# A change to a kernel

A Trainium2 kernel in raw Bass. Each change is traced through the code before it is run; then its result is given, and at the end why.

## The inputs

From the reference program:

~~~python
kernel_name = 'mk_gnn_ffn_d1_gnn_r8_6fe119'
~~~

The reference program's inputs, by name, type and shape:

~~~text
x: float32 [6250, 256]
src: int32 [200000]
dst: int32 [200000]
edge_attr_2: float32 [200000, 2]
L0_gnn_W_forward: float32 [64, 256]
L0_gnn_W_reverse: float32 [64, 256]
L0_gnn_attn_forward: float32 [1, 4, 64]
L0_ffn_gate_w: float32 [256, 16]
L0_ffn_gate_b: float32 [16]
L0_ffn_w1: float32 [16, 256, 512]
L0_ffn_b1: float32 [16, 512]
L0_ffn_w2: float32 [16, 512, 256]
L0_ffn_b2: float32 [16, 256]
L0_ffn_gamma: float32 [256]
L0_ffn_beta: float32 [256]
~~~

## The kernel

This version passes the check below. Parts that the changes do not touch are left out, as marked.

~~~python
from contextlib import ExitStack
import concourse.bass as bass
from concourse import mybir
F32 = mybir.dt.float32
BF16 = mybir.dt.bfloat16
I32 = mybir.dt.int32
U32 = mybir.dt.uint32
ALU = mybir.AluOpType
ACT = mybir.ActivationFunctionType
AX = mybir.AxisListType
ds = bass.ds
P = 128
N = 6250
D = 256
HD = 64
HEADS = 4
NT = -(-N // P)
NP = NT * P
LAST = N - (NT - 1) * P
U = 7
NG = NT // U
assert NG * U == NT and NG % 2 == 1
EDGES = 200000
K = 8
CHUNK = K * P
RING = 4
# ... lines 27 to 29 left out
W = 16
# ... lines 31 to 39 left out
ROW = 2 * COLS
NCB = NCH // 2
assert NCB <= P and UB <= P and UB * 7 == NU
E = 16
F = 512
KC = D // P
# ... lines 46 to 59 stand in the diff
def after(eng, sem, count):
    if isinstance(count, int) and count <= 0:
        return
    eng.wait_ge(sem, count)
def settle(eng, turns):
    eng.sem_inc(turns, 1)
def reuse(u, depth, unroll):
    d = 1
    while ((u - d) % unroll) % depth != u % depth:
        d += 1
    return d
# ... lines 71 to 75 left out
def alternate(eng, step):
    step(0, 0, 0)
    step(1, 1, 0)
    with eng.Fori(1, NG // 2) as k:
        for v in range(2):
            step(k * 2 + v, v, k)
    step(NG - 1, 0, NG // 2)
def build(nc, x, src, dst, attr, w_fwd, w_rev, w_fwd_t, w_rev_t, attn_t, gate_w, gate_b,
          w1, b1, w2, b2, gamma, beta, out):
# ... lines 85 to 91 stand in the diff
                return ctx.enter_context(nc.sbuf_tensor(name, shape, dt))
            def ps(name, shape, dt=F32):
                return ctx.enter_context(nc.psum_tensor(name, shape, dt))
            def sem(name):
                return ctx.enter_context(nc.semaphore(name))
            return sb, ps, sem
        sb, _, sem = tensors(whole)
        ident = sb("ident", [P, P])
        ones = sb("ones", [P, P])
# ... lines 101 to 107 stand in the diff
        more_turns = sb("more_turns", [1, 1], I32)
        run_end = sb("run_end", [1, E], I32)
        pad_row = sb("pad_row", [P, XROW])
        sent = [sem("rows_sent0"), sem("rows_sent1")]
        shared = sb("shared", [P, max(HEADS * (NP + W), E * FC * D)])
        w2_sb = shared[:, 0:E * FC * D].rearrange("p (e c d) -> p e c d", e=E, c=FC)
        w2_loaded = sem("second_weights_loaded")
# ... lines 115 to 122 left out
def stage_edges(nc, tensors, g):
    x, src, dst, attr, table, dispatched = (g[n] for n in ("x", "src", "dst", "attr", "table", "dispatched"))
    ident, ones, eps, iota_w, token_rows, acc, run_max, neg_shift = (
        g[n] for n in ("ident", "ones", "eps", "iota_w", "token_rows", "acc", "run_max", "neg_shift"))
    with ExitStack() as edges:
# ... lines 128 to 132 left out
        before = esb("before", [1, NCH], I32)
        behind = esb("behind", [P, NU])
        index = esb("index", [P, RING, K], I32)
        rows = esb("rows", [P, RING, K, ROW])
# ... lines 137 to 143 left out
        with ExitStack() as ctx:
            sb, ps, sem = tensors(ctx)
# ... lines 146 to 149 left out
            stats = sb("stats", [P, U, 6])
            mv = sb("mv", [P, U, 2])
            rstd = sb("rstd", [P, U])
            xn = sb("xn", [P, U, D])
# ... lines 154 to 256 left out
                    def step(i, v, k):
                        for u in range(U):
                            copy(i * U + u, u)
                            if u:
                                table_copy(i * U + u - 1, u - 1, i, v, k)
                            if u == U - 3 and not (isinstance(i, int) and i == NG - 1):
                                act.wait_ge(s_xn, (i + 1) * U)
                                deviation(i + 1)
                        table_copy(i * U + U - 1, U - 1, i, v, k)
                        act.wait_ge(s_tabc, (i + 1) * U)
                        act.dma_start(tv[i] if isinstance(i, int) else
                                      tv[ds(i, 1)].rearrange("g p u c -> (g p) u c"), tab[:, v, :, :])\
                           .then_inc(s_stored[v], 16)
# ... lines 270 to 296 left out
                    def step(i):
                        for u in range(U):
                            transpose(i * U + u, u)
                            if u:
                                product(i * U + u - 1, u - 1)
                        product(i * U + U - 1, U - 1)
# ... lines 303 to 336 left out
                    def link(ins):
                        done[0] += 1
                        ins.then_inc(s_chain, 1)
                        dve.wait_ge(s_chain, done[0])
# ... lines 341 to 449 left out
        with ExitStack() as ctx:
# ... lines 451 to 509 left out
            with nc.Block() as block:
                @block.sync
                def _(sp):
                    def step(c, s, it, _):
                        after(sp, gathered[s], 16 * K * it)
                        sp.dma_start(index[:, s, :], src[c] if isinstance(c, int)
                                     else src[ds(c, 1)].rearrange("a p k -> (a p) k")).then_inc(index_ready[s], 16)
# ... lines 517 to 519 left out
                    def step(c, s, it, _):
                        pool.wait_ge(index_ready[s], 16 * (it + 1))
                        after(pool, rows_used, c - RING + 1)
                        after(pool, rev_part, c - RING + 1)
                        settle(pool, turns)
                        gather(pool, s)
# ... lines 526 to 548 left out
                    def step(c, s, it, loaded):
                        v = s % 2
                        pe.wait_ge(msg_ready, c + 1)
                        pe.wait_ge(val_ready, c + 1)
                        after(pe, added, UPC * (c - 1))
                        sum_units(pe, p_win[:, v, :], v, hot_ex[:, v, :, :, :], UPC).then_inc(summed, 1)
                        with pe.If(loaded[s] > EXTRA - 1):
                            ahead, = load(pe, before[:, ds(c, 1)], NCH * (MAXWIN + 1))
                            with pe.Fori(0, loaded[s] >> 13) as j:
                                pe.wait_ge(x_hot, ahead + j + 1)
                                sum_units(pe, p_x[:, :], v, hot_ex_x[:, :, :, :], 1).then_inc(x_summed, 1)
                            pe.nop()
                    chunks(pe, begin, step)
                @block.vector
                def _(dve):
# ... lines 564 to 650 left out
                    dve.tensor_copy(iota_p, iota_w[:, :]).then_inc(s_iota, 1)
# ... lines 652 to 660 stand in the diff
    GB = 4
    GROUPS = [(0, GB), (GB, U)]
    with ExitStack() as ctx:
        sb, ps, sem = tensors(ctx)
# ... lines 665 to 670 left out
        eps_b = sb("eps_b", [P, HEADS])
# ... lines 672 to 678 stand in the diff
        nmr = sb("nmr3", [P, U])
        xn = sb("xn3", [P, 2, U, XROW])
        xt = sb("xt3", [P, 2, KC, P])
# ... lines 682 to 688 stand in the diff
        ones_b = sb("ones_b", [P, P], BF16)
        iota_e = sb("iota_e", [P, E])
        iota_m = sb("iota_m", [P, NT])
# ... lines 692 to 698 left out
        restart = sb("restart", [P, E, 1 + G])
# ... lines 700 to 706 stand in the diff
        ends = sb("ends", [P, E])
# ... lines 708 to 714 stand in the diff
        p_n = ps("p_n", [P, 2, 256])
# ... lines 716 to 728 left out
        s_x1 = sem("residual_added")
# ... lines 730 to 733 left out
        s_nm = sem("normalised3")
# ... lines 735 to 742 left out
        s_pre = sem("counts_summed")
# ... lines 744 to 757 stand in the diff
            return isinstance(i, int) and i == NG - 1
        def first(i):
            return isinstance(i, int) and i == 0
        with nc.Block() as block:
            @block.sync
# ... lines 763 to 779 stand in the diff
                    rows = nc.values_load_multi_w_load_instructions(
                        run_end[:, e:e + 4], engines=[sp.engine], min_val=0, max_val=SLOTS - P)[1]
# ... lines 782 to 789 stand in the diff
                pool.memset(earlier[:, :], 1.0).then_inc(s_c2, 1)
                pool.memset(pad_expert[:, :], float(E)).then_inc(s_c2, 1)
# ... lines 792 to 798 stand in the diff
                    pool.iota(tile[:, :], pattern=[[by, n]], base=0, channel_multiplier=rows,
                              allow_small_or_imprecise_dtypes=True).then_inc(s_c, 1)
                pool.iota(total[:, :, 0], pattern=[[CAP, E]], base=0, channel_multiplier=0,
                          allow_small_or_imprecise_dtypes=True).then_inc(s_c, 1)
                pool.wait_ge(s_c2, 4)
                pool.affine_select(out=earlier[:, :], in_=earlier[:, :], compare_op=ALU.is_gt, fill=0.0,
                                   base=0, pattern=[[1, P]], channel_multiplier=-1).then_inc(s_c, 1)
                for pad in (pad_expert, pad_far):
                    pool.affine_select(out=pad[:, :], in_=pad[:, :], compare_op=ALU.is_ge, fill=0.0,
                                       base=-LAST, pattern=[[0, 1]], channel_multiplier=1).then_inc(s_c, 1)
                pool.memset(restart[:, :, 0:1], 0.0).then_inc(s_c, 1)
                def step(i, v, k):
                    if not first(i):
                        dispatch(i - 1, 1 - v)
                def dispatch(i, v):
                    pool.wait_ge(s_nm, (i + 1) * U)
# ... lines 815 to 824 left out
            def _(act):
                act.wait_ge(s_top, 1)
                act.activation(eps4[:, :], top4[:, :], ACT.Exp, bias=neg_shift[0:HEADS, 0:1]).then_inc(s_eps, 1)
                def stage(i):
                    for u in range(U):
                        t = i * U + u
                        after(act, s_gt, t - reuse(u, GB, U) + 1)
                        act.activation(staged[:, u % GB, :, :], acc[:, :, ds(t * P, P)], ACT.Copy).then_inc(s_st, 1)
                def totals(i):
                    act.wait_ge(s_pre, i + 1)
                    after(act, s_slot, STEPS * i)
                    act.activation(total[:, :, 1:1 + G], p_n[:, 1, 0:E * G].rearrange("p (e g) -> p e g", g=G),
                                   ACT.Copy).then_inc(s_tot, 1)
                def step(i, v, k):
                    if not first(i):
                        totals(i - 1)
# ... lines 841 to 850 stand in the diff
                        act.wait_ge(s_xt, t + 1)
                        after(act, s_l, t - reuse(u, 2, U) + 1)
# ... lines 853 to 857 left out
                def deviation(i):
                    act.wait_ge(s_mv, i + 1)
                    act.activation(rstd[:, :], mv[:, :, 1], ACT.Sqrt, bias=eps[:, 0:1]).then_inc(s_sd, 1)
                stage(0)
                deviation(0)
                alternate(act, step)
                totals(NG - 1)
                act.wait_ge(s_st, NT)
# ... lines 866 to 873 stand in the diff
                pe.transpose(p_s[0:HEADS, 0:P], head_max[:, :], ident[:, :]).then_inc(s_hmt, 1)
# ... lines 875 to 878 left out
                pe.wait_ge(s_c, CONSTANTS)
# ... lines 880 to 923 left out
            def _(dve):
# ... lines 925 to 932 left out
                done = [0]
                def link(ins):
                    done[0] += 1
                    ins.then_inc(s_chain, 1)
                    dve.wait_ge(s_chain, done[0])
                link(dve.tensor_copy(eps_b[:, :], p_s[:, P:P + HEADS]))
                dve.wait_ge(s_in, 32)
                dve.wait_ge(s_c, CONSTANTS)
                def attention(i, v, k):
                    for q, (a, b) in enumerate(GROUPS):
# ... lines 943 to 948 left out
                        dve.reciprocal(inv[:, a:b, :], inv[:, a:b, :]).then_inc(s_den, 1)
                        dve.wait_ge(s_den, i * 4 + 2 * q + 2)
                        for u in range(a, b):
                            t = i * U + u
                            after(dve, s_x1, t - U + 1)
                            dve.tensor_tensor(attn[:, u, :].rearrange("p (h f) -> p h f", h=HEADS),
# ... lines 955 to 966 stand in the diff
                    def next_step(ins):
# ... lines 968 to 986 left out
                def best_two(i, v, k):
# ... lines 988 to 997 left out
                    settle(dve, turns)
                    for u in range(U):
# ... lines 1000 to 1006 stand in the diff
                        link(dve.tensor_scalar(top_g[:, U - 1, :], top_g[:, U - 1, :], pad_expert[:, 0:1], None,
                                               ALU.add))
                    dve.tensor_tensor(takes[:, :, :],
                                      top_g[:, :, :].rearrange("p u k -> p (u k)").unsqueeze(1)
                                      .broadcast_to([P, E, G]),
# ... lines 1012 to 1025 stand in the diff
                    settle(dve, turns)
                    for u in range(U):
                        last = dve.bn_aggr(mv[:, u, :], stats[:, u, :])
                    last.then_inc(s_mv, 1)
                def inverse(i):
                    dve.wait_ge(s_sd, i + 1)
                    dve.reciprocal(rstd[:, :], rstd[:, :]).then_inc(s_rc, 1)
                    dve.wait_ge(s_rc, 2 * i + 1)
                    dve.scalar_tensor_tensor(out=nmr[:, :], in0=mv[:, :, 0], scalar=-1.0, in1=rstd[:, :],
                                             op0=ALU.mult, op1=ALU.mult).then_inc(s_rc, 1)
                def step(i, v, k):
                    if not first(i):
                        slots(i - 1, 1 - v)
                    if not final(i):
                        attention(i + 1, 1 - v, k + v)
                        statistics(i + 1, 1 - v)
                    best_two(i, v, k)
                    if not final(i):
                        inverse(i + 1)
                attention(0, 0, 0)
                statistics(0, 0)
# ... lines 1047 to 1057 stand in the diff
                link(dve.tensor_reduce(ntile[:, :], many[:, :, :], AX.X, ALU.add))
                link(dve.tensor_tensor_scan(ends[:, :], ones[:, 0:E], ntile[:, :], 0.0, ALU.mult, ALU.add))
# ... lines 1060 to 1074 left out
                link(dve.tensor_reduce(turns_f[:, :], turn_f[:, :], AX.X, ALU.add))
                link(dve.tensor_scalar(turns_f[:, :], turns_f[:, :], -2.0, None, ALU.add))
# ... lines 1077 to 1096 stand in the diff
        hid_t = sb("hid_t", [P, 2, FC, P])
        b2_t = sb("b2_t", [P, R5, D])
        ys = sb("ys", [P, R5, D])
        p_x = ps("p_x4", [P, 2, 512])
        p_h = ps("p_h", [P, 2, 2, 512])
        p_y = ps("p_y", [P, 2, 512])
        turns = sem("pool_turns4")
        s_b1 = sem("hidden_biases")
        s_second = sem("second_known")
        s_xs = [sem(f"xs_loaded{u}") for u in range(R5)]
# ... lines 1107 to 1112 left out
        s_w1 = [sem(f"first_weights_loaded{u}") for u in range(R5)]
# ... lines 1114 to 1119 stand in the diff
                                                             min_val=LEAST - 2, max_val=NJ // R5 - 2)[1]
            for r in range(R5):
                step(r, r, 0, False)
            with eng.Fori(1, more + 1) as i:
                for r in range(R5):
                    step(i * R5 + r, r, i, False)
            end = nc.s_assert_within(more + 1, LEAST - 1, NJ // R5 - 1)
            for r in range(R5):
                step(end * R5 + r, r, end, True)
            return more + 2
# ... lines 1130 to 1134 left out
        with nc.Block() as block:
            @block.gpsimd
            def _(pool):
                def step(j, r, i, last):
                    pool.wait_ge(s_bi, j + 1)
                    pool.wait_ge(s_ys, j + 1)
                    settle(pool, turns)
                    pool.indirect_dma_start(
# ... lines 1143 to 1151 stand in the diff
                state = {}
                def fetch(j, r, e, row):
                    after(sp, s_h, j - R5 + 1)
                    sp.dma_start(w1_r[:, r, :, :], g["w1"][ds(e, 1)].rearrange("a (c p) f -> (a p) c f", p=P))\
# ... lines 1156 to 1161 stand in the diff
                                 .partition_broadcast(P)).then_inc(s_b2[r], 16)
                def step(j, r, i, last):
                    if behind(r, last, AHEAD):
                        return
                    if r == 0:
                        state["e"] = load(sp, expert_of_tile, i, AHEAD, 1 if last else R5)
                        state["row"] = load(sp, row_of_tile, i, AHEAD, 1 if last else R5, E * CAP)
                    fetch(j + AHEAD, (r + AHEAD) % R5, state["e"][r], state["row"][r])
                for v in range(2):
                    sp.wait_ge(sent[v], 16 * 2 * U * ((NG + 1 - v) // 2))
# ... lines 1172 to 1177 left out
            def _(act):
                def rows_t(j, u):
                    act.wait_ge(s_t, j + 1)
# ... lines 1181 to 1186 stand in the diff
                    for c in range(FC // 2):
                        last = act.activation(hid_t[:, u, c, :], p_h[:, u, 0, c * P:(c + 1) * P], ACT.Relu,
                                              bias=b1_sb[:, ds(e * FC + c, 1)])
                    last.then_inc(s_r, 1)
                state = {}
# ... lines 1192 to 1201 stand in the diff
                turns_of(act, step)
            @block.tensor
            def _(pe):
                def rows_t(j, r, i):
                    pe.wait_ge(s_xs[r % R5], 16 * (i + r // R5 + 1))
# ... lines 1207 to 1235 left out
                def step(j, r, i, last):
                    u = r % 2
                    if r == 0:
                        experts[0] = load(pe, expert_of_tile, i, 0, R5)
                    if not behind(r, last, 1):
                        first_layer(j + 1, 1 - u, r + 1, i)
                    if not behind(r, last, 2):
                        rows_t(j + 2, r + 2, i)
                    second_layer(j, u, experts[0][r])
                turns_of(pe, step)
            @block.vector
            def _(dve):
# ... lines 1248 to 1255 left out
                def step(j, r, i, last):
                    if r == 0:
                        state["e"] = load(dve, expert_of_tile, i, 0, R5)
# ... lines 1259 to 1312 stand in the diff
                    return rows[t * P:(t + n - 1) * P + real, :].rearrange("(u p) d -> p u d", p=real)
                return rows.rearrange("(g u p) d -> g p u d", p=P, u=U)[ds(i, 1)].rearrange("g p u d -> (g p) u d")
            @block.sync
# ... lines 1316 to 1342 stand in the diff
                sp.wait_ge(s_out[0], 16 * (last_k + 2))
# ... lines 1344 to 1407 stand in the diff
                    settle(dve, turns)
# ... lines 1409 to 1425 stand in the diff
    return rows[:, ds(t, 1), at:at + n].rearrange("p a d -> p (a d)")
# ... lines 1427 to 1465 left out
~~~

## The check

Each version is built for the chip and then run in the instruction-level simulator with its race detector on. The run must end, and the outputs must be finite and agree with the reference within bounds. A version can fail by a data race, a semaphore race, a deadlock, NaN or inf, wrong values, a read of memory that it has not written, or a refusal by the build. The simulator fills memory that was never written with NaN and refuses most reads of bytes that still belong to an earlier tile. The race detector takes semaphore waits and drains, with what follows from them, as order. Queue order serves between TensorE's matmuls and transposes, except in the row-tile case below; on another engine it does not order a compute instruction's write after an earlier compute instruction's read, whatever the distance. It also counts as data races, when nothing orders them, two engines on one PSUM bank and 32-partition quadrant, reads included; two matmuls from different row tiles of one tiling mode into one bank and quadrant; and two Pool instructions in which different Q7 cores both read or both write the same 16 partitions, the cores being counted from each operand's start partition. A wait on an engine's compute instruction covers its earlier compute instructions. Most reads of SBUF or PSUM bytes last written under another tensor's name are refused, padding included.

## Change 1, to the kernel above

~~~diff
--- before.py
+++ after.py
@@ -46,14 +46,14 @@
 FC = F // P
 R5 = 4
 LEAST = -(-2 * N // P // R5)
-assert LEAST >= 3
+assert LEAST >= 6 and NT == 2 * (LEAST - 4) + NT % (LEAST - 4)
 NJ = (2 * N + E * (P - 1)) // P + 1
 NJ += -NJ % R5
 CAP = -(-(N + P) // P) * P
 SLOTS = E * CAP + P
-XROW = D + 2
+XROW = D + 3
 STEPS = 5
-CONSTANTS = 13
+CONSTANTS = 14
 FAR = 1.0e6
 LN_EPS = 1e-5
 HEADROOM = 40.0
@@ -85,7 +85,6 @@
     table = nc.dram_tensor("node_table", (NP, ROW), F32).ap()
     dispatched = nc.dram_tensor("dispatched", (SLOTS, XROW), F32).ap()
     expert_rows = nc.dram_tensor("expert_rows", (2 * NP, D), F32).ap()
-    residual = nc.dram_tensor("residual", (NP, D), F32).ap()
     with ExitStack() as whole:
         def tensors(ctx):
             def sb(name, shape, dt=F32):
@@ -101,7 +100,6 @@
         eps = sb("eps", [P, 1])
         iota_w = sb("iota_w", [P, W])
         token_rows = sb("token_rows", [P, NT, D])
-        top_w = sb("top_w", [P, NT, 2])
         expert_f = sb("expert_f", [P, NJ])
         expert_of_tile = sb("expert_of_tile", [1, NJ], I32)
         row_of_tile = sb("row_of_tile", [1, NJ], I32)
@@ -652,9 +650,9 @@
                     chunks(dve, begin, step)
                     finish(NCH - 1, RING - 1)
 def stage_nodes(nc, tensors, g):
-    token_rows, top_w, expert_f, expert_of_tile, row_of_tile, more_turns, run_end, pad_row, residual, dispatched = (
-        g[n] for n in ("token_rows", "top_w", "expert_f", "expert_of_tile", "row_of_tile", "more_turns", "run_end",
-                       "pad_row", "residual", "dispatched"))
+    token_rows, expert_f, expert_of_tile, row_of_tile, more_turns, run_end, pad_row, dispatched = (
+        g[n] for n in ("token_rows", "expert_f", "expert_of_tile", "row_of_tile", "more_turns", "run_end",
+                       "pad_row", "dispatched"))
     ident, ones, eps, acc, run_max, neg_shift, sent = (
         g[n] for n in ("ident", "ones", "eps", "acc", "run_max", "neg_shift", "sent"))
     G = 2 * U
@@ -672,7 +670,6 @@
         inv = sb("inv", [P, U, HEADS])
         staged = sb("staged", [MSG, GB, HEADS, P])
         attn = sb("attn", [P, U, D])
-        x1 = sb("x1", [P, 2, U, D])
         stats = sb("stats3", [P, U, 6])
         mv = sb("mv3", [P, U, 2])
         rstd = sb("rstd3", [P, U])
@@ -682,7 +679,6 @@
         logits = sb("logits", [P, U, E])
         best = sb("best", [P, U, 8])
         best_i = sb("best_i", [P, U, 8], U32)
-        top_v = sb("top_v", [P, NT, 2])
         top_g = sb("top_g", [P, U, 2])
         token = sb("token", [P, U])
         earlier = sb("earlier", [P, P], BF16)
@@ -700,7 +696,7 @@
         place = sb("place", [P, E, G])
         slot_f = sb("slot_f", [P, G])
         slot_i = sb("slot_i", [P, 2, G], I32)
-        spare = x1[:, :, :, :].rearrange("p v u d -> p (v u d)")
+        spare = sb("spare", [P, E * NT + (2 + E) * NJ])
         many = spare[:, 0:E * NT].rearrange("p (e t) -> p e t", e=E)
         start, row_f = (spare[:, E * NT + m * NJ:E * NT + (m + 1) * NJ] for m in range(2))
         ntile = sb("ntile", [P, E])
@@ -708,7 +704,6 @@
         cmp = spare[:, E * NT + 2 * NJ:E * NT + (2 + E) * NJ].rearrange("p (j e) -> p j e", e=E)
         turn_f = sb("turn_f", [P, NJ // R5])
         turns_f = sb("turns_f", [P, 1])
-        gap = sb("gap", [P, NT])
         p_g = ps("p_g", [P, GB, 512])
         p_t = ps("p_t", [P, 2, 512])
         p_l = ps("p_l", [P, 512])
@@ -744,14 +739,10 @@
         s_tot = sem("totals_copied")
         s_slot = sem("slot_steps")
         s_ready = sem("slots_ready")
-        s_out = [sem("residual_stored0"), sem("residual_stored1")]
-        s_kept = [sem("rows_kept0"), sem("rows_kept1")]
         s_c = sem("constants3")
         s_c2 = sem("constants3_chain")
         s_run = sem("run_ends_ready")
         s_pad = sem("padding_written")
-        s_gap = sem("logit_gap")
-        s_exp = sem("second_exp")
         turns = sem("dve_turns3")
         pool_turns = sem("pool_turns3")
         def final(i):
@@ -763,17 +754,6 @@
             def _(sp):
                 sp.dma_start(gate_w[:, :, :], g["gate_w"].rearrange("(c p) e -> p c e", p=P)).then_inc(s_in, 16)
                 sp.dma_start(gate_b[:, :], g["gate_b"].partition_broadcast(P)).then_inc(s_in, 16)
-                rv = residual.rearrange("(g u p) d -> g p u d", p=P, u=U)
-                def step(i, v, k):
-                    sp.wait_ge(s_x1, (i + 1) * U)
-                    sp.dma_start(rv[i] if isinstance(i, int) else
-                                 rv[ds(i, 1)].rearrange("g p u d -> (g p) u d"), x1[:, v, :, :])\
-                      .then_inc(s_out[v], 16)
-                    sp.wait_ge(s_nm, (i + 1) * U)
-                    sp.dma_start(token_rows[:, ds(i * U, U), :], xn[:, v, :, 0:D]).then_inc(s_kept[v], 16)
-                alternate(sp, step)
-                for v in range(2):
-                    sp.wait_ge(s_out[v], 16 * ((NG + 1 - v) // 2))
                 sp.wait_ge(s_run, 1)
                 sp.wait_ge(s_c, CONSTANTS)
                 for e in range(0, E, 4):
@@ -782,8 +762,6 @@
                     for row in rows:
                         sp.dma_start(dispatched[ds(row, P), :], pad_row[:, :]).then_inc(s_pad, 16)
                 sp.dma_start(dispatched[E * CAP:SLOTS, :], pad_row[:, :]).then_inc(s_pad, 16)
-                for v in range(2):
-                    sp.wait_ge(s_kept[v], 16 * ((NG + 1 - v) // 2))
                 sp.wait_ge(s_pad, 16 * (E + 1))
             @block.gpsimd
             def _(pool):
@@ -792,7 +770,8 @@
                 pool.memset(pad_far[:, :], FAR).then_inc(s_c2, 1)
                 pool.memset(restart[:, :, :], 1.0).then_inc(s_c2, 1)
                 pool.memset(pad_row[:, 0:D], 0.0).then_inc(s_c, 1)
-                pool.memset(pad_row[:, D:XROW], FAR).then_inc(s_c, 1)
+                pool.memset(pad_row[:, D:D + 2], FAR).then_inc(s_c, 1)
+                pool.memset(pad_row[:, D + 2:XROW], 0.0).then_inc(s_c, 1)
                 pool.memset(ones_b[:, :], 1.0).then_inc(s_c, 1)
                 for tile, n, by, rows in ((iota_e, E, 1, 0), (iota_m, NT, P, 0), (iota_j, NJ, 1, 0),
                                           (region, E, CAP, 0), (token, U, P, 1)):
@@ -841,10 +820,9 @@
                     if not final(i):
                         stage(i + 1)
                     act.wait_ge(s_rc, 2 * i + 2)
-                    after(act, s_kept[v], 16 * k)
                     after(act, sent[v], 16 * G * k)
                     for u in range(U):
-                        act.activation(xn[:, v, u, 0:D], x1[:, v, u, :], ACT.Identity,
+                        act.activation(xn[:, v, u, 0:D], tile_row(token_rows, i * U + u), ACT.Identity,
                                        bias=nmr[:, u:u + 1], scale=rstd[:, u:u + 1]).then_inc(s_nm, 1)
                     for u in range(U):
                         t = i * U + u
@@ -866,8 +844,6 @@
                 for e in range(E):
                     act.dma_start(g["w2_sb"][:, e, :, :], g["w2"][e].rearrange("(c p) d -> p c d", p=P))\
                        .then_inc(g["w2_loaded"], 16)
-                act.wait_ge(s_gap, 1)
-                act.activation(gap[:, :], gap[:, :], ACT.Exp).then_inc(s_exp, 1)
             @block.tensor
             def _(pe):
                 pe.wait_ge(s_hm, 1)
@@ -955,12 +931,10 @@
                                               sums[:, u - a, :, 0:HD],
                                               inv[:, u, :].unsqueeze(2).broadcast_to([P, HEADS, HD]), ALU.mult)\
                                .then_inc(s_attn, 1)
-                    after(dve, s_nm, (i - 1) * U)
-                    after(dve, s_out[v], 16 * k)
                     for u in range(U):
                         t = i * U + u
                         dve.wait_ge(s_attn, t + 1)
-                        dve.tensor_tensor(x1[:, v, u, :], attn[:, u, :], tile_row(token_rows, t), ALU.add)\
+                        dve.tensor_tensor(tile_row(token_rows, t), attn[:, u, :], tile_row(token_rows, t), ALU.add)\
                            .then_inc(s_x1, 1)
                 def slots(i, v):
                     n = [0]
@@ -1000,7 +974,6 @@
                         last = dve.max_index(best_i[:, u, :], best[:, u, :], logits[:, u, :])
                     last.then_inc(s_besti, 1)
                     dve.wait_ge(s_besti, i + 1)
-                    dve.tensor_copy(top_v[:, ds(i * U, U), :], best[:, :, 0:2])
                     dve.tensor_copy(top_g[:, :, :], best_i[:, :, 0:2]).then_inc(s_top2, 1)
                     dve.wait_ge(s_top2, 2 * i + 1)
                     if final(i):
@@ -1012,14 +985,16 @@
                                       iota_e[:, :].unsqueeze(2).broadcast_to([P, E, G]), ALU.is_equal)\
                        .then_inc(s_take, 1)
                     after(dve, sent[v], 16 * G * k)
+                    dve.tensor_tensor(xn[:, v, :, D + 2], best[:, :, 1], best[:, :, 0], ALU.subtract)
                     dve.tensor_copy(xn[:, v, :, D + 1], top_g[:, :, 1])
                     dve.tensor_copy(xn[:, v, :, D], token[:, :]).then_inc(s_top2, 1)
                     dve.wait_ge(s_top2, 2 * i + 2)
                     dve.tensor_scalar(token[:, :], token[:, :], float(U * P), None, ALU.add)
                 def statistics(i, v):
+                    dve.wait_ge(s_x1, (i + 1) * U)
+                    settle(dve, turns)
                     for u in range(U):
-                        dve.wait_ge(s_x1, i * U + u + 1)
-                        last = dve.bn_stats(stats[:, u, :], x1[:, v, u, :])
+                        last = dve.bn_stats(stats[:, u, :], tile_row(token_rows, i * U + u))
                     last.then_inc(s_bn, 1)
                     dve.wait_ge(s_bn, i + 1)
                     after(dve, s_nm, i * U)
@@ -1047,11 +1022,7 @@
                 inverse(0)
                 alternate(dve, step)
                 slots(NG - 1, 0)
-                dve.tensor_tensor(gap[:, :], top_v[:, :, 1], top_v[:, :, 0], ALU.subtract).then_inc(s_gap, 1)
                 dve.tensor_copy(run_end[:, :], total[0:1, :, 0]).then_inc(s_run, 1)
-                for v in range(2):
-                    dve.wait_ge(s_out[v], 16 * ((NG + 1 - v) // 2))
-                dve.wait_ge(s_nm, NT)
                 link(dve.tensor_tensor(region[:, :], total[:, :, 0], region[:, :], ALU.subtract))
                 link(dve.tensor_tensor(many[:, :, :], region[:, :].unsqueeze(2).broadcast_to([P, E, NT]),
                                        iota_m[:, :].unsqueeze(1).broadcast_to([P, E, NT]), ALU.is_gt))
@@ -1077,20 +1048,23 @@
                 dve.tensor_copy(more_turns[:, :], turns_f[0:1, :])
                 dve.tensor_copy(expert_of_tile[:, :], expert_f[0:1, :])
                 dve.tensor_copy(row_of_tile[:, :], row_f[0:1, :])
-                dve.wait_ge(s_exp, 1)
-                link(dve.tensor_scalar(top_w[:, :, 1], gap[:, :], 1.0, None, ALU.add))
-                link(dve.reciprocal(top_w[:, :, 0], top_w[:, :, 1]))
-                link(dve.tensor_tensor(top_w[:, :, 1], gap[:, :], top_w[:, :, 0], ALU.mult))
 def stage_experts(nc, tensors, g):
-    token_rows, top_w, expert_of_tile, row_of_tile, more_turns, expert_f, sent = (
-        g[n] for n in ("token_rows", "top_w", "expert_of_tile", "row_of_tile", "more_turns", "expert_f", "sent"))
-    ident, eps, dispatched, expert_rows, residual, w2_sb, w2_loaded = (
-        g[n] for n in ("ident", "eps", "dispatched", "expert_rows", "residual", "w2_sb", "w2_loaded"))
+    token_rows, expert_of_tile, row_of_tile, more_turns, expert_f, sent = (
+        g[n] for n in ("token_rows", "expert_of_tile", "row_of_tile", "more_turns", "expert_f", "sent"))
+    ident, eps, dispatched, expert_rows, w2_sb, w2_loaded = (
+        g[n] for n in ("ident", "eps", "dispatched", "expert_rows", "w2_sb", "w2_loaded"))
     with ExitStack() as ctx:
         sb, ps, sem = tensors(ctx)
         w1_r = sb("w1_ring", [P, R5, KC, F])
         b1_sb = sb("b1_sb", [P, E * FC])
         second = sb("second", [P, R5])
+        is_first = sb("is_first", [P, R5])
+        odds = sb("odds", [P, R5])
+        first_w = sb("first_w", [P, R5])
+        change = sb("change", [P, R5])
+        weight = sb("weight", [P, R5])
+        own = sb("own", [P, 2, D])
+        beta = sb("beta", [P, D])
         back = sb("back", [P, R5, 1], I32)
         xs = sb("xs", [P, R5, XROW])
         xt = sb("xt4", [P, 2, KC, P])
@@ -1114,6 +1088,13 @@
         s_y = sem("result_summed")
         s_ys = sem("result_ready")
         s_bi = sem("back_index_ready")
+        s_first = sem("first_known")
+        s_own = sem("own_row_ready")
+        s_sum = sem("bias_added")
+        s_odds = sem("odds_ready")
+        s_weight = sem("weight_steps")
+        s_beta = sem("beta_loaded")
+        s_xb = sem("beta_added")
         s_gone = [sem(f"result_scattered{u}") for u in range(R5)]
         def turns_of(eng, step):
             more, = nc.values_load_multi_w_load_instructions(more_turns[:, :], engines=[eng.engine],
@@ -1143,9 +1124,31 @@
                         out=expert_rows, out_offset=bass.IndirectOffsetOnAxis(ap=back[:, r, :], axis=0),
                         in_=ys[:, r, :], in_offset=None, bounds_check=2 * NP - 1, oob_is_err=False)\
                         .then_inc(s_gone[r], 16)
-                n = turns_of(pool, step)
+                def with_beta(t):
+                    pool.tensor_tensor(tile_row(token_rows, t), tile_row(token_rows, t), beta[:, :], ALU.add)\
+                        .then_inc(s_xb, 1)
+                more, = nc.values_load_multi_w_load_instructions(more_turns[:, :], engines=[pool.engine],
+                                                                 min_val=LEAST - 2, max_val=NJ // R5 - 2)[1]
+                for r in range(R5):
+                    step(r, r, 0, False)
+                pool.wait_ge(s_beta, 16)
+                for t in range(NT % (LEAST - 4)):
+                    with_beta(t)
+                with pool.Fori(1, LEAST - 3) as i:
+                    for r in range(R5):
+                        step(i * R5 + r, r, i, False)
+                        if r % 2:
+                            with_beta(i * 2 + (NT % (LEAST - 4)) - 2 + r // 2)
+                with pool.Fori(LEAST - 3, more + 1) as i:
+                    for r in range(R5):
+                        step(i * R5 + r, r, i, False)
+                end = nc.s_assert_within(more + 1, LEAST - 1, NJ // R5 - 1)
+                for r in range(R5):
+                    step(end * R5 + r, r, end, True)
+                n = more + 2
                 for r in range(R5):
                     pool.wait_ge(s_gone[r], n * 16)
+                pool.wait_ge(s_xb, NT)
             @block.sync
             def _(sp):
                 AHEAD = R5 - 1
@@ -1156,6 +1159,7 @@
                         .then_inc(s_w1[r], 16)
                     after(sp, s_t, j - R5 + 1)
                     after(sp, s_bi, j - R5 + 1)
+                    after(sp, s_own, j - R5 + 1)
                     sp.dma_start(xs[:, r, :], dispatched[ds(row, P), :]).then_inc(s_xs[r], 16)
                     after(sp, s_ys, j - R5 + 1)
                     sp.dma_start(b2_t[:, r, :], g["b2"][ds(e, 1), :].rearrange("a d -> (a d)")
@@ -1181,6 +1185,10 @@
                     after(act, s_h, j - 1)
                     act.activation(xt[:, u, :, :], p_x[:, u, 0:D].rearrange("p (c n) -> p c n", c=KC), ACT.Copy)\
                        .then_inc(s_tc, 1)
+                def odds_of(j, r, i):
+                    act.wait_ge(s_xs[r], 16 * (i + 1))
+                    after(act, s_weight, 4 * (j - R5) + 4)
+                    act.activation(odds[:, r:r + 1], xs[:, r, D + 2:D + 3], ACT.Exp).then_inc(s_odds, 1)
                 def relu(j, u, e):
                     act.wait_ge(s_h, j + 1)
                     after(act, s_y, j - 1)
@@ -1192,10 +1200,18 @@
                 def step(j, r, i, last):
                     if r == 0:
                         state["e"] = load(act, expert_of_tile, i, 0, R5)
+                    odds_of(j, r, i)
                     relu(j, r % 2, state["e"][r])
                     if not behind(r, last, 2):
                         rows_t(j + 2, r % 2)
+                    own_row(j, r)
+                def own_row(j, r):
+                    act.wait_ge(s_first, j + 1)
+                    after(act, s_ys, j - 1)
+                    act.activation(own[:, r % 2, :], xs[:, r, 0:D], ACT.Copy, scale=is_first[:, r:r + 1])\
+                       .then_inc(s_own, 1)
                 act.dma_start(b1_sb[:, :], g["b1"]).then_inc(s_b1, 16)
+                act.dma_start(beta[:, :], g["beta"].partition_broadcast(P)).then_inc(s_beta, 16)
                 rows_t(0, 0)
                 rows_t(1, 1)
                 act.wait_ge(s_b1, 16)
@@ -1259,54 +1275,70 @@
                     relu(j, r % 2, state["e"][r])
                     after(dve, s_gone[r], 16 * i)
                     dve.wait_ge(s_xs[r], 16 * (i + 1))
-                    dve.tensor_tensor(second[:, r:r + 1], xs[:, r, D + 1:XROW], expert_f[:, ds(j, 1)], ALU.is_equal)\
+                    dve.tensor_tensor(second[:, r:r + 1], xs[:, r, D + 1:D + 2], expert_f[:, ds(j, 1)], ALU.is_equal)\
                        .then_inc(s_second, 1)
                     dve.wait_ge(s_second, j + 1)
+                    dve.tensor_scalar(is_first[:, r:r + 1], second[:, r:r + 1], -1.0, 1.0, ALU.mult, ALU.add)\
+                       .then_inc(s_first, 1)
                     dve.scalar_tensor_tensor(out=back[:, r, :], in0=second[:, r:r + 1], scalar=float(NP),
                                              in1=xs[:, r, D:D + 1], op0=ALU.mult, op1=ALU.add).then_inc(s_bi, 1)
+                    dve.wait_ge(s_odds, j + 1)
+                    dve.tensor_scalar(first_w[:, r:r + 1], odds[:, r:r + 1], 1.0, None, ALU.add).then_inc(s_weight, 1)
+                    dve.scalar_tensor_tensor(out=change[:, r:r + 1], in0=odds[:, r:r + 1], scalar=1.0,
+                                             in1=second[:, r:r + 1], op0=ALU.subtract, op1=ALU.mult)\
+                       .then_inc(s_weight, 1)
+                    dve.wait_ge(s_weight, 4 * j + 2)
+                    dve.reciprocal(first_w[:, r:r + 1], first_w[:, r:r + 1]).then_inc(s_weight, 1)
+                    dve.wait_ge(s_weight, 4 * j + 3)
+                    dve.scalar_tensor_tensor(out=weight[:, r:r + 1], in0=change[:, r:r + 1], scalar=1.0,
+                                             in1=first_w[:, r:r + 1], op0=ALU.add, op1=ALU.mult).then_inc(s_weight, 1)
                     dve.wait_ge(s_y, j + 1)
                     dve.wait_ge(s_b2[r], 16 * (i + 1))
-                    dve.tensor_tensor(ys[:, r, :], p_y[:, r % 2, 0:D], b2_t[:, r, :], ALU.add).then_inc(s_ys, 1)
+                    dve.tensor_tensor(p_y[:, r % 2, 0:D], p_y[:, r % 2, 0:D], b2_t[:, r, :], ALU.add)\
+                       .then_inc(s_sum, 1)
+                    dve.wait_ge(s_sum, j + 1)
+                    dve.wait_ge(s_weight, 4 * j + 4)
+                    dve.wait_ge(s_own, j + 1)
+                    dve.scalar_tensor_tensor(out=ys[:, r, :], in0=p_y[:, r % 2, 0:D], scalar=weight[:, r:r + 1],
+                                             in1=own[:, r % 2, :], op0=ALU.mult, op1=ALU.add).then_inc(s_ys, 1)
                 dve.wait_ge(s_b1, 16)
                 turns_of(dve, step)
     with ExitStack() as ctx:
         sb, ps, sem = tensors(ctx)
         gamma = sb("gamma", [P, D])
-        y0, y1 = (g["shared"][:, m * 2 * U * D:(m + 1) * 2 * U * D].rearrange("p (v u d) -> p v u d", v=2, u=U)
-                  for m in range(2))
-        beta = sb("beta", [P, D])
-        res = sb("res", [P, 2, U, D])
-        mix = sb("mix", [P, 2, U, D])
-        norm = sb("norm", [P, 2, U, D])
-        done = g["shared"][:, 4 * U * D:6 * U * D].rearrange("p (v u d) -> p v u d", v=2, u=U)
+        y0, y1, out_rows = (g["shared"][:, m * 2 * U * D:(m + 1) * 2 * U * D]
+                            .rearrange("p (v u d) -> p v u d", v=2, u=U) for m in range(3))
         stats = sb("stats5", [P, U, 6])
         mv = sb("mv5", [P, U, 2])
         rstd = sb("rstd5", [P, U])
         nmr = sb("nmr5", [P, U])
-        s_g = sem("gamma_beta_loaded")
-        s_rb = sem("beta_added")
+        ON_POOL = 4
+        RN = 4
+        p_y1 = ps("p_y1", [P, U - ON_POOL, 512])
+        p_norm = ps("p_norm", [P, RN, 512])
+        s_g = sem("gamma_loaded")
         s_y0 = [sem(f"first_rows_loaded{v}") for v in range(2)]
         s_y1 = [sem(f"second_rows_loaded{v}") for v in range(2)]
-        s_res = [sem(f"residual_loaded{v}") for v in range(2)]
-        s_m0 = sem("first_choice_added")
-        s_m1 = sem("second_choice_added")
+        s_yc = sem("second_row_in_psum")
+        s_zd = sem("rows_added_dve")
+        s_zp = sem("rows_added_pool")
         s_bn = sem("stats_ready5")
         s_mv = sem("mean_var_ready5")
         s_sd = sem("deviation_ready5")
         s_rc = sem("rstd_ready5")
         s_nm = sem("normalised5")
         s_gm = sem("gamma_applied")
-        s_pgm = sem("gamma_applied_pool")
         s_f = sem("final_ready")
         s_out = [sem(f"final_stored{v}") for v in range(2)]
         turns = sem("dve_turns5")
-        ON_DVE = 5
         last_k = NG // 2
         with nc.Block() as block:
             def tiles(i):
                 return [(0, U, P)] if not final(i) else [(0, U - 1, P), (U - 1, 1, LAST)]
             def final(i):
                 return isinstance(i, int) and i == NG - 1
+            def loads(i, k):
+                return 16 * (k + 1) if not final(i) else 16 * (k + 2)
             def dram(rows, i, u, n, real):
                 if isinstance(i, int):
                     t = i * U + u
@@ -1316,27 +1348,21 @@
             def _(sp):
                 whole_groups = g["out"][0:(NG - 1) * U * P, :]
                 def load(i, v):
-                    after(sp, s_m1, (i - 1) * U)
+                    after(sp, s_nm, (i - 1) * U)
                     for u, n, real in tiles(i):
                         for to, of, loaded in ((y0, expert_rows[0:NP], s_y0), (y1, expert_rows[NP:2 * NP], s_y1)):
                             sp.dma_start(to[0:real, v, u:u + n, :], dram(of, i, u, n, real)).then_inc(loaded[v], 16)
-                def load_residual(i, v):
-                    after(sp, s_f, (i - 1) * U)
-                    for u, n, real in tiles(i):
-                        sp.dma_start(res[0:real, v, u:u + n, :], dram(residual, i, u, n, real)).then_inc(s_res[v], 16)
                 def store(i, v):
                     sp.wait_ge(s_f, (i + 1) * U)
                     for u, n, real in tiles(i):
                         to = g["out"] if isinstance(i, int) else whole_groups
-                        sp.dma_start(dram(to, i, u, n, real), done[0:real, v, u:u + n, :]).then_inc(s_out[v], 16)
+                        sp.dma_start(dram(to, i, u, n, real), out_rows[0:real, v, u:u + n, :]).then_inc(s_out[v], 16)
                 def step(i, v, k):
                     load(i, v)
                     if isinstance(i, int) and i == 0:
                         sp.dma_start(gamma[:, :], g["gamma"].partition_broadcast(P)).then_inc(s_g, 16)
-                        sp.dma_start(beta[:, :], g["beta"].partition_broadcast(P)).then_inc(s_g, 16)
                     if not (isinstance(i, int) and i < 2):
                         store(i - 2, v)
-                    load_residual(i, v)
                 alternate(sp, step)
                 store(NG - 2, 1)
                 store(NG - 1, 0)
@@ -1344,64 +1370,55 @@
                 sp.wait_ge(s_out[1], 16 * last_k)
             @block.scalar
             def _(act):
+                def second_rows(i, v, k):
+                    act.wait_ge(s_y1[v], loads(i, k))
+                    after(act, s_zd, i * (U - ON_POOL))
+                    for u in range(ON_POOL, U):
+                        act.activation(p_y1[:, u - ON_POOL, 0:D], y1[:, v, u, :], ACT.Copy).then_inc(s_yc, 1)
                 def step(i, v, k):
                     act.wait_ge(s_mv, i + 1)
                     act.activation(rstd[:, :], mv[:, :, 1], ACT.Sqrt, bias=eps[:, 0:1]).then_inc(s_sd, 1)
                     act.wait_ge(s_rc, 2 * i + 2)
-                    after(act, s_f, (i - 1) * U)
                     for u in range(U):
-                        act.activation(norm[:, v, u, :], mix[:, v, u, :], ACT.Identity, bias=nmr[:, u:u + 1],
+                        after(act, s_gm, i * U + u - reuse(u, RN, U) + 1)
+                        act.activation(p_norm[:, u % RN, 0:D], y0[:, v, u, :], ACT.Identity, bias=nmr[:, u:u + 1],
                                        scale=rstd[:, u:u + 1]).then_inc(s_nm, 1)
+                    if not final(i):
+                        second_rows(i + 1, 1 - v, k + v)
+                second_rows(0, 0, 0)
                 alternate(act, step)
             @block.gpsimd
             def _(pool):
-                pool.wait_ge(s_g, 32)
-                on_pool = U - ON_DVE
+                def add_rows(i, v, k):
+                    pool.wait_ge(s_y0[v], loads(i, k))
+                    pool.wait_ge(s_y1[v], loads(i, k))
+                    for u in range(ON_POOL):
+                        pool.tensor_tensor(y0[:, v, u, :], y0[:, v, u, :], y1[:, v, u, :], ALU.add).then_inc(s_zp, 1)
                 def step(i, v, k):
-                    pool.wait_ge(s_res[v], 16 * (k + 1) if not final(i) else 16 * (k + 2))
+                    if not final(i):
+                        add_rows(i + 1, 1 - v, k + v)
                     for u in range(U):
-                        pool.tensor_tensor(res[:, v, u, :], res[:, v, u, :], beta[:, :], ALU.add).then_inc(s_rb, 1)
-                    for u in range(ON_DVE, U):
-                        pool.wait_ge(s_nm, i * U + u + 1)
-                        pool.tensor_tensor(norm[:, v, u, :], norm[:, v, u, :], gamma[:, :], ALU.mult)\
-                            .then_inc(s_pgm, 1)
-                    after(pool, s_out[v], 16 * k)
-                    for u in range(U):
-                        pool.wait_ge(s_rb, i * U + u + 1)
-                        if u < ON_DVE:
-                            pool.wait_ge(s_gm, i * ON_DVE + u + 1)
-                        else:
-                            pool.wait_ge(s_pgm, i * on_pool + u - ON_DVE + 1)
-                        pool.tensor_tensor(done[:, v, u, :], norm[:, v, u, :], res[:, v, u, :], ALU.add)\
+                        t = i * U + u
+                        pool.wait_ge(s_gm, t + 1)
+                        pool.tensor_tensor(out_rows[:, v, u, :], out_rows[:, v, u, :], tile_row(token_rows, t), ALU.add)\
                             .then_inc(s_f, 1)
+                add_rows(0, 0, 0)
                 alternate(pool, step)
             @block.vector
             def _(dve):
-                def weight(t, c):
-                    return top_w[:, t, c:c + 1] if isinstance(t, int) else \
-                        top_w[:, ds(t, 1), c:c + 1].rearrange("p a b -> p (a b)")
-                def scale(i, v):
-                    for u in range(ON_DVE):
-                        dve.wait_ge(s_nm, i * U + u + 1)
-                        dve.tensor_tensor(norm[:, v, u, :], norm[:, v, u, :], gamma[:, :], ALU.mult).then_inc(s_gm, 1)
+                on_dve = U - ON_POOL
                 def step(i, v, k):
-                    count = 16 * (k + 1) if not final(i) else 16 * (k + 2)
-                    dve.wait_ge(s_y0[v], count)
-                    after(dve, s_nm, (i - 1) * U)
+                    dve.wait_ge(s_y0[v], loads(i, k))
+                    for u in range(ON_POOL, U):
+                        dve.wait_ge(s_yc, i * on_dve + u - ON_POOL + 1)
+                        dve.tensor_tensor(y0[:, v, u, :], y0[:, v, u, :], p_y1[:, u - ON_POOL, 0:D], ALU.add)\
+                           .then_inc(s_zd, 1)
                     for u in range(U):
-                        t = i * U + u
-                        dve.scalar_tensor_tensor(out=mix[:, v, u, :], in0=y0[:, v, u, :], scalar=weight(t, 0),
-                                                 in1=tile_row(token_rows, t), op0=ALU.mult, op1=ALU.add)\
-                           .then_inc(s_m0, 1)
-                    dve.wait_ge(s_y1[v], count)
-                    for u in range(U):
-                        t = i * U + u
-                        dve.wait_ge(s_m0, t + 1)
-                        dve.scalar_tensor_tensor(out=mix[:, v, u, :], in0=y1[:, v, u, :], scalar=weight(t, 1),
-                                                 in1=mix[:, v, u, :], op0=ALU.mult, op1=ALU.add).then_inc(s_m1, 1)
-                    for u in range(U):
-                        dve.wait_ge(s_m1, i * U + u + 1)
-                        last = dve.bn_stats(stats[:, u, :], mix[:, v, u, :])
+                        if u < ON_POOL:
+                            dve.wait_ge(s_zp, i * ON_POOL + u + 1)
+                        else:
+                            dve.wait_ge(s_zd, i * on_dve + u - ON_POOL + 1)
+                        last = dve.bn_stats(stats[:, u, :], y0[:, v, u, :])
                     last.then_inc(s_bn, 1)
                     dve.wait_ge(s_bn, i + 1)
                     after(dve, s_nm, i * U)
@@ -1409,17 +1426,18 @@
                     for u in range(U):
                         last = dve.bn_aggr(mv[:, u, :], stats[:, u, :])
                     last.then_inc(s_mv, 1)
-                    if isinstance(i, int) and i == 0:
-                        dve.wait_ge(s_g, 32)
-                    else:
-                        scale(i - 1, 1 - v)
                     dve.wait_ge(s_sd, i + 1)
                     dve.reciprocal(rstd[:, :], rstd[:, :]).then_inc(s_rc, 1)
                     dve.wait_ge(s_rc, 2 * i + 1)
                     dve.scalar_tensor_tensor(out=nmr[:, :], in0=mv[:, :, 0], scalar=-1.0, in1=rstd[:, :],
                                              op0=ALU.mult, op1=ALU.mult).then_inc(s_rc, 1)
+                    after(dve, s_out[v], 16 * k)
+                    for u in range(U):
+                        dve.wait_ge(s_nm, i * U + u + 1)
+                        dve.tensor_tensor(out_rows[:, v, u, :], p_norm[:, u % RN, 0:D], gamma[:, :], ALU.mult)\
+                           .then_inc(s_gm, 1)
+                dve.wait_ge(s_g, 16)
                 alternate(dve, step)
-                scale(NG - 1, 0)
 def tile_row(rows, t, at=0, n=D):
     if isinstance(t, int):
         return rows[:, t, at:at + n]
~~~

### Trace

1. Hunks in order.
- Constants: LEAST assert, XROW = 259, CONSTANTS = 14.
- `residual`, `top_w`, `x1`, `top_v` and `gap` go, with `s_out`, `s_kept`, `s_gap` and `s_exp`. `spare` becomes its own tensor.
- Stage nodes: the SP residual loop is removed, a third `pad_row` memset is added, `xn` reads `token_rows`, x1 is written in place into `token_rows`, column D+2 carries the logit gap, and `statistics` waits once.
- Experts: new `is_first`, `odds`, `first_w`, `change`, `weight`, `own`, `beta`. Pool adds beta to `token_rows`; ACT gets `odds_of` and `own_row`; DVE gets the weight chain and writes `p_y` in place.
- Last stage: y0, y1 and out_rows lie in `shared`; PSUM `p_y1` and `p_norm`; Pool, ACT and DVE are reshuffled; new `loads(i, k)`.

2. Constants. LEAST = ceil(ceil(12500/128)/4) = ceil(98/4) = 25. NT = 49, 49 % 21 = 7, and 2*21 + 7 = 49, so the assert holds. NJ = 116. One memset on `s_c` is added, so 13 becomes 14.

3. Pool beta loop. Turn 0, then tiles 0..6. `Fori(1, 22)` gives i*2 + 5 + r//2: i=1 gives 7 and 8, i=11 gives 27 and 28, i=21 gives 47 and 48. Every tile is touched once. `Fori(22, more+1)` is non-empty since more >= 23, and the turn total is more+2. `pool.wait_ge(s_beta, 16)` covers the load, and `pool.wait_ge(s_xb, NT)` ends it. Nothing else printed in that stage touches `token_rows`.

4. In-place x1. Could ACT read a row before DVE adds? ACT waits `s_rc, 2 * i + 2`; `inverse(i)` follows `statistics(i)`, which waits `s_x1, (i + 1) * U`. Closed. DVE's removed `s_nm` and `s_out` waits protected only `x1` slots, now gone; `spare` no longer aliases it.

5. Column D+2. The write comes after `sent[v]`, reads `best` after `s_besti`, and precedes the `s_top2` increment on the same engine, waited for at 2*i+2. The next `max` on `best` therefore follows that read. Pad rows hold 0 there, so exp gives 1, finite.

6. Removed tail of stage nodes. The last three `tensor_copy` into `more_turns`, `expert_of_tile` and `row_of_tile` no longer have a chained wait after them. Order to the next stage rests on the end of the Block; the Trainium skill does not say what that emits. It remains a small doubt, not a finding.

7. Experts, weights. For j: two increments, wait 4j+2, reciprocal, wait 4j+3, weight, wait 4j+4. First choice: change = 0, weight = 1/(1+odds). Second: (odds-1+1)/(1+odds). Correct. `odds` reuse waits 4(j-4)+4, after both readers of j-4.

8. Experts, slots. `own[r % 2]` waits `s_ys, j - 1`, which is ys(j-2). `xs` reuse waits `s_own, j - R5 + 1`, which also covers the earlier `odds` read on ACT. `is_first` is overwritten only after DVE waited `s_own` at j-4. `p_y` is fp32 and DVE takes one PSUM input in each instruction, which the PSUM page of the Trainium skill allows. PE's wait before rewriting `p_y` is in left-out lines.

9. Experts, deadlock. ACT `own_row(j)` needs `s_first`, which DVE raises before waiting for `s_own`. SP `fetch(j+3)` needs own(j-1), which follows rows_t(j+1), whose data was fetched at step j-2. No cycle.

10. Last stage, space. y0, y1 and out_rows take 10752 of 25152 floats of `shared`. PSUM takes 3 + 4 = 7 banks. Fine.

11. Last stage, load waits. SP's `load(6, 0)` is traced with integer 6, so `tiles` gives two pieces. Each of `s_y0[0]` and `s_y1[0]` goes 48 → 64 → 80, groups 0, 2 and 4 having given 48. `loads(i, k)` returns `16 * (k + 2)` = 80 only if `final(i)`, which needs `isinstance(i, int)`. Who calls it for group 6? On Pool and ACT, `add_rows(i + 1, 1 - v, k + v)` and `second_rows(i + 1, 1 - v, k + v)`, called from step 5.

12. Is step 5 an integer? `alternate` runs 0 and 1 as integers, then `with eng.Fori(1, NG // 2) as k` with `step(k * 2 + v, v, k)` for k = 1, 2, and last `step(6, 0, 3)`. Step 5 is k=2, v=1 inside the Fori, so i is an expression and so is i + 1. `final(i + 1)` is False and `loads` returns 16 * (k + v + 1) = 16 * 4 = 64. The integer step 6 does not call `add_rows` or `second_rows` again, because of `if not final(i)`. Groups 1 (16), 2 (32), 3 (32), 4 (48) and 5 (48) are right; group 6 is 16 short.

13. Consequence. Pool waits for 64 on `s_y0[0]` and `s_y1[0]` while two DMAs per semaphore are in flight from one SP trip, with no wait between them. The DMA page of the Trainium skill says that completion is not FIFO per issuing engine and that two DMAs in flight sharing a semaphore can fill each other's count. So either DMA's increment can meet the wait for 64. Pool's tiles u=0..3 lie in the first piece, which is not known to have landed.

14. ACT in `second_rows(6)` also waits for 64, then reads `y1[:, 0, u, :]` for u = 4, 5, 6. Tile 6 is written by the second DMA, `y1[0:106, 0, 6:7, :]`, whose increment is the one to 80. That read is unordered too. DVE waits for 80 on `s_y0[0]` only, and nothing waits for 80 on `s_y1[0]`.

15. Remaining places. `p_norm` reuse for u=0 goes back 3, to bank 0 of tile 4, guarded by `s_gm`. `p_y1` waits `s_zd, i * 3`. `load` waits `s_nm, (i - 1) * U`, downstream of every reader of y0 and y1. `out_rows` waits `s_out[v], 16 * k`. All hold.

16. Weighing. The short wait for group 6 holds on every schedule. It is met first at Pool's wait for 64, which two unordered increments can satisfy, ahead of the unordered read of y1 tile 6 on ACT. Forecast: a semaphore race at that wait, with a data race on `y1` as the nearest alternative report.

Verdict before the run: it fails with a semaphore race (chance of passing: 5 in 100).

### Result

The version failed with a semaphore race.

~~~text
SemaphoreRace: Pool (I-8953) waits for semaphore $234 first_rows_loaded0 >= 64, which can be met by SP (I-8630) (incremented it to 64) and also by SP (I-8632) (incremented it to 80): on hardware the wait may pass after either.
~~~

## Trying a fix

Steps 11 to 13 found this fault: the Pool wait for 64 on `first_rows_loaded0` is group 6's, called from the loop, and SP's increments to 64 and 80 are its two unordered pieces. Both semaphores need a last increment at 64 that covers both pieces.

~~~diff
--- before.py
+++ after.py
@@ -1320,4 +1320,5 @@
         s_y0 = [sem(f"first_rows_loaded{v}") for v in range(2)]
         s_y1 = [sem(f"second_rows_loaded{v}") for v in range(2)]
+        s_part = sem("last_full_tiles_loaded")
         s_yc = sem("second_row_in_psum")
         s_zd = sem("rows_added_dve")
@@ -1339,5 +1340,5 @@
                 return isinstance(i, int) and i == NG - 1
             def loads(i, k):
-                return 16 * (k + 1) if not final(i) else 16 * (k + 2)
+                return 16 * (k + 1)
             def dram(rows, i, u, n, real):
                 if isinstance(i, int):
@@ -1351,6 +1352,9 @@
                     after(sp, s_nm, (i - 1) * U)
                     for u, n, real in tiles(i):
+                        if u:
+                            sp.wait_ge(s_part, 32)
                         for to, of, loaded in ((y0, expert_rows[0:NP], s_y0), (y1, expert_rows[NP:2 * NP], s_y1)):
-                            sp.dma_start(to[0:real, v, u:u + n, :], dram(of, i, u, n, real)).then_inc(loaded[v], 16)
+                            sp.dma_start(to[0:real, v, u:u + n, :], dram(of, i, u, n, real))\
+                              .then_inc(s_part if n == U - 1 else loaded[v], 16)
                 def store(i, v):
                     sp.wait_ge(s_f, (i + 1) * U)
~~~

Each semaphore now rises once per group, so group 6 brings it to 64. SP issues the last tile only after `s_part` has reached 32, so 64 covers both pieces for Pool, ACT and DVE. The new SP wait needs only those two DMAs, so it closes no cycle. One semaphore is added where the change removed several. The remaining risk is a second fault that this one hid, such as the unwaited copies of step 6. Chance of passing: 84 in 100.

The patched version passed the check.

The pass confirms that with one last increment to 64 on each semaphore, ordered after the first piece, Pool's, ACT's and DVE's waits cover group 6; the patched version was not run on a chip. It cures the fault and keeps the change. It gives up an overlap: SP holds the last tile's loads and `store(i - 2, v)` until six tiles have landed. The feared second fault did not show. The stores need no such mend: `16 * (last_k + 2)` counts both pieces.

## Why change 1 failed

A wait on a shared semaphore covers a load only if its count includes every piece, or if the last increment is ordered after the other pieces. Pool's wait for 64 raced because the increment to 80 was ordered neither after that wait nor after the increment to 64, so the two DMAs could fill each other's count, as step 13 says. Before the change the count was taken in the group's own step, where the integer 6 chose the larger one. A chip could be harmed (not run): Pool may add rows not yet landed.

The trace in hindsight. The forecast was right. Steps 11 and 12 decided it, and step 13 foresaw the two increments of the message. Recounted, the waits of groups 1 to 5 match their loads. ACT's unordered read in step 14, from the same short count, is gone in the patched version: the last increment on `s_y1[0]` now comes after the first piece has landed and with tile 6 itself. Step 6 left open the end of the Block and step 8 PE's wait in left-out lines; the patched version keeps both places and passed the simulator, which settles nothing about a chip.

To carry over. When a wait moves one loop step ahead of its group, evaluate its count with the argument that the caller really passes: a test like `isinstance(i, int)` can fail for the last group when it is reached from inside a `Fori`, as here, and then a group loaded in more pieces gets too small a count.
